# A change to a kernel

A Trainium2 kernel in Tile. Each change is traced through the code before it is run; then its result is given, and at the end why.

## The inputs

From the reference program:

~~~python
kernel_name = 'mk_conv_attn_hybrid_d4_conv_nchw96_1eb0de'
~~~

The reference program's inputs, by name, type and shape:

~~~text
x: float32 [4, 96, 64, 64]
L0_conv_in_norm_g: float32 [96]
L0_conv_in_norm_b: float32 [96]
L0_conv_in_proj_w: float32 [384, 96]
L0_conv_conv_w: float32 [192, 1, 3, 3]
L0_conv_conv_b: float32 [192]
L0_conv_x_proj_w: float32 [4, 38, 192]
L0_conv_dt_w: float32 [4, 192, 6]
L0_conv_dt_b: float32 [4, 192]
L0_conv_A_logs: float32 [768, 16]
L0_conv_Ds: float32 [768]
L0_conv_out_norm_g: float32 [192]
L0_conv_out_norm_b: float32 [192]
L0_conv_out_proj_w: float32 [96, 192]
L1_conv_weight: float32 [96, 96, 3, 3]
L1_conv_bias: float32 [96]
L1_conv_offset_w: float32 [18, 96, 3, 3]
L1_conv_offset_b: float32 [18]
L1_conv_mask_w: float32 [9, 96, 3, 3]
L1_conv_mask_b: float32 [9]
L2_attn_w1: float32 [192, 96]
L2_attn_bn1_gamma: float32 [192]
L2_attn_bn1_beta: float32 [192]
L2_attn_bn1_mean: float32 [192]
L2_attn_bn1_var: float32 [192]
L2_attn_r: float32 [192, 192]
L2_attn_i: float32 [192, 192]
L2_attn_rb: float32 [192]
L2_attn_ib: float32 [192]
L2_attn_w2: float32 [96, 192]
L2_attn_bn2_gamma: float32 [96]
L2_attn_bn2_beta: float32 [96]
L2_attn_bn2_mean: float32 [96]
L2_attn_bn2_var: float32 [96]
L2_ffn_W1: float32 [384, 96]
L2_ffn_b1: float32 [384]
L2_ffn_W2: float32 [96, 384]
L2_ffn_b2: float32 [96]
L3_attn_Wqkv: float32 [96, 288]
L3_attn_bqkv: float32 [288]
L3_attn_Wff: float32 [96, 96]
L3_attn_bff: float32 [96]
L3_ffn_W1: float32 [384, 96]
L3_ffn_b1: float32 [384]
L3_ffn_W2: float32 [96, 384]
L3_ffn_b2: float32 [96]
~~~

## The kernel

This version passes the check below. Parts that the changes do not touch are left out, as marked.

~~~python
from contextlib import ExitStack
import numpy as np
import concourse.bass as bass
import concourse.tile as tile
from concourse import mybir
F32 = mybir.dt.float32
F16 = mybir.dt.float16
BF16 = mybir.dt.bfloat16
F8 = mybir.dt.float8e5
I32 = mybir.dt.int32
U32 = mybir.dt.uint32
AF = mybir.ActivationFunctionType
ALU = mybir.AluOpType
PSUM = bass.MemoryType.PSUM
DRAM = bass.MemoryType.DRAM
B, C, H, W = 4, 96, 64, 64
# ... lines 17 to 19 left out
T = 1024
NT = L // T
CH = 512
NCH = L // CH
# ... lines 24 to 33 left out
def prepare(x, **w):
# ... lines 35 to 86 left out
    om = np.concatenate([ow[0::2], ow[1::2], w["L1_conv_mask_w"].reshape(9, C, 9)])
# ... lines 88 to 136 left out
class Step:
    def __init__(self, work, wait=0.0, holds=0, new=False, takes="", frees=""):
        self.work, self.wait, self.holds, self.new = work, wait, holds, new
        self.takes, self.frees = takes.split(), frees.split()
def cost(pe=0.0, dve=0.0, act=0.0, pool=0.0, **more):
    return Step((pe, dve, act, pool), **more)
def wait(us=0.0, **more):
    return Step((0.0,) * 4, us, **more)
NOTHING = wait()
BLOCKED = object()
PE, DVE, ACT, POOL = range(4)
# ... lines 148 to 151 left out
class Clock:
    def __init__(self):
        self.ends = [0.0] * 4
        self.own = 0.0
# ... lines 156 to 158 left out
    def now(self):
        return max(self.ends[DVE], self.due) if self.own is None else self.own
# ... lines 161 to 163 left out
    def has_room(self, work, ready):
        now = self.now()
        idle = self.idle if self.own is None else self.own
        if self.own is None and work[DVE] and self.beside >= BESIDE:
            return False
        first = next((e for e in (PE, ACT, DVE, POOL) if work[e]), None)
        if ready > (now if first is None else max(self.ends[first], idle)):
            return False
        return all(not w or e <= now + a for w, e, a in zip(work, self.ends, AHEAD))
    def precede(self, work):
        if self.enter and work[DVE] and self.own is None and self.entered + MARGIN <= self.ends[DVE]:
            self.enter()
    def add(self, engine, us, ready):
        self.ends[engine] = max(self.ends[engine], ready) + us
        return self.ends[engine]
    def queue(self, step, ready):
        end = ready
        for engine in (PE, ACT):
            if step.work[engine]:
                end = self.add(engine, step.work[engine], end)
        ends = [end]
        for engine in (DVE, POOL):
            if step.work[engine]:
                ends.append(self.add(engine, step.work[engine], end))
        self.beside += step.work[DVE]
        return max(ends) + step.wait
class Chain:
    def __init__(self, steps, ready):
        self.steps, self.ready = steps, ready
        self.done, self.holds, self.new, self.takes = 0, 0, True, []
        self.kind = steps.gi_code
def pipe(net, chains, width, every=0, lane=None, **tiles):
    chains, active = iter(chains), []
    clock, known, more = net.clock, net.known, True
    end, free = clock.now(), tiles
    while True:
        if more and len(active) < width:
            steps = next(chains, None)
# ... lines 202 to 208 left out
        for n, chain in enumerate(active):
            if chain.new and not net.has_bank(1 + (n > 0 and not active[0].holds)):
                continue
            if any(
                a.done <= chain.done + every
                for a in active[:n]
                if lane is None or (a.kind is lane) == (chain.kind is lane)
            ):
                continue
            if not all(free.get(tag, net.arrived.get(tag, 0)) > 0 for tag in chain.takes):
# ... lines 219 to 224 left out
        for tag in chain.takes:
# ... lines 226 to 234 left out
        for tag in step.frees:
# ... lines 236 to 240 left out
        chain.holds, chain.new, chain.takes = step.holds, step.new, step.takes
        yield None
    yield wait(max(0.0, end - clock.now()))
# ... lines 244 to 247 left out
class Stream:
    def __init__(self, net, work, own=False):
        self.net, self.work, self.ready, self.over, self.piped = net, work, 0.0, False, False
        self.held, self.own = 0, own
    def step(self):
        net = self.net
        net.stream = self
# ... lines 255 to 270 left out
class Net:
    def __init__(self, ctx, tc, ins):
        self.tc, self.nc, self.ins = tc, tc.nc, ins
        nc = self.nc
        self.const = ctx.enter_context(tc.tile_pool(name="const", bufs=1))
        self.dram = ctx.enter_context(tc.tile_pool(name="scratch", bufs=1, space=DRAM))
        self.psum = ctx.enter_context(tc.tile_pool(name="mm", bufs=3, space=PSUM))
# ... lines 278 to 280 left out
        for n in (C, DI):
            t = self.to_row[n] = self.const.tile([128, 65], F32, name=f"to_row{n}")
            nc.vector.memset(t, 0.0)
            nc.vector.memset(t[:, 1:2], 1.0 / n)
        self.eps = self.const.tile([128, 1], F32, name="eps")
        nc.vector.memset(self.eps, 1e-5)
        self.one = self.const.tile([128, 1], F32, name="one")
        nc.vector.memset(self.one, 1.0)
        self.exp_and_log()
        self.sampled = set()
# ... lines 291 to 297 stand in the diff
        self.nc.sync.dma_start(t, src)
        return t
# ... lines 300 to 310 stand in the diff
    def exp_and_log(self):
        self.nc.scalar.preload_act_table_set("natural_log_exp_and_others")
    def in_program_order(self):
        last = {}
        why = mybir.DependencyInfo(mybir.DependencyClass.NoSync, mybir.DependencyReason.DATA)
        for ins in list(self.nc.cur_bb.bb.instructions):
            if not ins.is_executable:
                continue
            if ins.engine in last:
                self.tc.add_manual_dep(ins, last[ins.engine], why, reason="program order")
            last[ins.engine] = ins.name
    def inv_sqrt_steps(self, out, var, tmp, p):
        nc, eps = self.nc, self.eps[:p]
        nc.scalar.activation(out, var, AF.Ln, bias=eps)
        nc.scalar.activation(out, out, AF.Exp, scale=-0.5)
        nc.scalar.activation(tmp, out, AF.Square)
        yield cost(act=1.9)
        nc.vector.scalar_tensor_tensor(tmp, var, eps, tmp, ALU.add, ALU.mult)
        nc.vector.tensor_scalar(tmp, tmp, -0.5, 1.5, ALU.mult, ALU.add)
        nc.vector.tensor_mul(out, out, tmp)
        yield cost(dve=2.2)
# ... lines 332 to 334 left out
    def group_norm_stats(self, x, pool, key, stats, st=None):
        nc = self.nc
        if st is None:
            st = pool.tile([C, NCH, 6], F32, name=f"gnst{key}", tag="gnst")
            for j in range(NCH):
                nc.vector.bn_stats(st[:, j, :], x[:, j * CH : (j + 1) * CH])
# ... lines 341 to 343 left out
        nc.vector.bn_aggr(mv, st)
        yield cost(dve=0.4)
        self.hold(1)
        gm = self.mm(f"gnps{key}", C)
        nc.tensor.matmul(gm[:, 0:1], lhsT=self.grp3, rhs=mv[:, 0:1], start=True, stop=True)
        yield cost(pe=0.3)
# ... lines 350 to 353 left out
        nc.vector.scalar_tensor_tensor(dv[:, 1:2], dv[:, 0:1], dv[:, 0:1], mv[:, 1:2], ALU.mult, ALU.add)
        self.hold(-1)
        yield cost(dve=1.6)
        self.hold(1)
        gv = self.mm(f"gnpv{key}", C)
        nc.tensor.matmul(gv[:, 0:1], lhsT=self.grp3, rhs=dv[:, 1:2], start=True, stop=True)
        yield cost(pe=0.3)
# ... lines 361 to 363 left out
    def centred(self, x, cen, dst, key, pool, bias=None, groups=(0, 1), arriving=False):
        nc = self.nc
        var = self.mm(f"lnv{key}")
        self.hold(1)
        sqs = {}
        def chain(j):
            yield wait(new=True, takes=f"sq x{j}" if arriving else "sq")
            cs = slice(j * CH, (j + 1) * CH)
            pc = self.mm(f"lnc{key}_{j}")
# ... lines 373 to 379 left out
            else:
                nc.scalar.activation(sq, pc, AF.Square, bias=bias)
                nc.scalar.activation(d, view(pc), AF.Identity, bias=bias)
            yield cost(pe=1.1, act=1.2, frees=f"v{j // 4}")
        def sums(r):
            yield wait(takes=f"v{r}")
# ... lines 386 to 393 left out
            yield cost(pe=1.3, frees="sq sq sq sq")
        def chains():
            for r in groups:
                for q in range(4):
                    yield chain(4 * r + q)
                yield sums(r)
        yield from pipe(self, chains(), 5, every=-99, sq=4, v0=-3, v1=-3)
# ... lines 401 to 405 left out
    def spread(self, rstd, j, n, key):
        pb = self.mm(f"lnb{key}_{j}")
        row = self.ident[:, j : j + 1].to_broadcast([128, 128])
# ... lines 409 to 412 left out
class Unit:
    def __init__(self, b, k, step, g, i, q):
# ... lines 415 to 420 left out
        self.key = f"{b}_{k}_{self.j}_{g}_{self.s}"
        self.first_of_block = i == 0 and q == 0
        self.first_of_step = self.first_of_block and g == 0
        self.ts = slice(self.j * T, (self.j + 1) * T)
# ... lines 425 to 427 left out
class Layer0:
    def __init__(self, ctx, net, x1):
        self.net, self.x1 = net, x1
        tc, nc, ins = net.tc, net.nc, net.ins
        wp = ctx.enter_context(tc.tile_pool(name="l0w", bufs=1))
# ... lines 433 to 445 left out
        with tc.tile_pool(name="l0prep", bufs=1) as tp:
# ... lines 447 to 450 left out
            nc.vector.tensor_mul(cw, cw, w_in[:, :256].unsqueeze(1).to_broadcast([C, 9, 256]))
            nc.sync.dma_start(self.wc_d, cw)
        dram = net.dram
        self.u_d = [dram.tile([DI, L], F32, name=f"u{b}") for b in range(B)]
        self.z_d = [dram.tile([DI, L], F32, name=f"z{b}") for b in range(B)]
        self.de_d = [dram.tile([KG, DI, L], F32, name=f"de{b}") for b in range(B)]
        self.du_d = [dram.tile([KG, NCH, DI // 32, 3 * 32, CH], BF16, name=f"du{b}") for b in range(B)]
        self.bc_d = [dram.tile([KG, 2 * NS, L], F32, name=f"bcd{b}") for b in range(B)]
        self.y_d = [dram.tile([KG, DI, L], F32, name=f"y{b}") for b in range(B)]
        self.sp = ctx.enter_context(tc.tile_pool(name="l0s", bufs=2))
# ... lines 461 to 465 left out
    def first(self):
        net = self.net
        tc, nc = net.tc, net.nc
        b = 0
        with tc.tile_pool(name=f"l0u{b}", bufs=1) as up, tc.tile_pool(name=f"l0b{b}", bufs=1) as sm:
# ... lines 471 to 475 left out
            with tc.tile_pool(name=f"l0a{b}", bufs=1) as big, tc.tile_pool(name=f"l0i{b}", bufs=1) as cp:
                pad = big.tile([C, PW, PW], F32, name=f"pad{b}", tag="pad")
                weights = self.conv_weights(b, cp)
# ... lines 479 to 498 left out
    def before(self, b):
        net = self.net
        tc, nc, ins = net.tc, net.nc, net.ins
        with tc.tile_pool(name=f"l0u{b}", bufs=1) as up:
            us = []
            yield from self.inputs(b, up, us)
            with tc.tile_pool(name=f"l0b{b}", bufs=1) as sm:
                xp_a, xp_c = (net.load(q, sm) for q in ("xp_a", "xp_c"))
                dtw = net.load("dtw", sm)
                yield wait(4.0)
                xdbl = {}
                def chains():
                    yield self.projected(b, 0, us, xp_a, xp_c, sm, xdbl, (1, 0))
                    for j in range(NCH):
                        for ks in ((1,), (0, 1), (3,), (2, 3), (0,), (2,)):
                            yield self.steps(b, ks, j, us, dtw, sm, xdbl)
                        if j + 1 < NCH:
                            yield self.projected(b, j + 1, us, xp_a, xp_c, sm, xdbl, (1, 0))
# ... lines 517 to 530 left out
    def inputs(self, b, up, us):
        tc = self.net.tc
        x = self.tokens(b, up, us)
        with tc.tile_pool(name=f"l0a{b}", bufs=1) as big:
            pad = big.tile([C, PW, PW], F32, name=f"pad{b}", tag="pad")
            yield from self.normed_rows(b, x, pad)
            with tc.tile_pool(name=f"l0i{b}", bufs=1) as sm:
                weights = self.conv_weights(b, sm)
                yield wait(4.0)
# ... lines 540 to 543 left out
    def normed_rows(self, b, x, pad):
        net, rows, as_rows = self.net, self.rows, self.as_rows
        tc, nc = net.tc, net.nc
        with tc.tile_pool(name=f"l0n{b}", bufs=2) as sm:
            for edge in (pad[:, 0, :], pad[:, PW - 1, :], pad[:, :, 0], pad[:, :, PW - 1]):
                nc.gpsimd.memset(edge, 0.0)
            yield wait(4.0)
# ... lines 551 to 580 left out
    def conv(self, b, j, pad, us, weights, sm):
        net, rows, as_rows = self.net, self.rows, self.as_rows
# ... lines 583 to 621 left out
        yield cost(pe=2.0, act=3.8)
# ... lines 623 to 626 left out
        yield wait(frees=f"zt c{j}")
    def projected(self, b, j, us, xp_a, xp_c, sm, xdbl, qs, takes=""):
        net = self.net
        nc = net.nc
        cs = slice(j * CH, (j + 1) * CH)
        if takes:
            yield wait(new=True, takes=takes)
# ... lines 634 to 648 left out
    def steps(self, b, ks, j, us, dtw, sm, xdbl):
        net = self.net
# ... lines 651 to 656 left out
        yield wait(new=True, takes="ex lw")
# ... lines 658 to 663 left out
        nc.scalar.activation(ex, ex, AF.Exp, scale=-1.0)
        lw, w1 = tile_of("lw", 2), tile_of("w1", 2)
        nc.scalar.activation(lw, ex, AF.Ln, bias=net.one)
        nc.scalar.activation(w1, ex, AF.Identity, bias=net.one)
        yield cost(pe=2.2 if both else 1.1, act=2.7, holds=1, takes="rl")
        nc.vector.scalar_tensor_tensor(w1, w1, -1.0, ex, ALU.add, ALU.subtract)
        yield cost(dve=0.7, holds=1)
        nc.gpsimd.tensor_sub(lw, lw, w1)
        yield cost(pool=1.3, holds=1)
        nc.vector.scalar_tensor_tensor(pd, pd, 0.0, lw, ALU.max, ALU.add)
        if both and ks[0] % 2 == ks[1] % 2:
            q, xc = ks[0] % 2, us[2]
            own, far = slice(64 * q, 64 * q + 64), slice(64 - 64 * q, 128 - 64 * q)
# ... lines 677 to 691 left out
        yield cost(dve=1.4, holds=1, frees="lw")
        rl = tile_of("rl", 2)
        nc.scalar.copy(rl, pd)
        yield cost(act=0.6)
# ... lines 696 to 698 left out
        yield wait(takes="du", frees="rl")
        du = sm.tile([128, 3, CH], BF16, name=f"du{tk}", tag="du", bufs=2)
        nc.scalar.copy(du[:, 0, :], ex)
        yield cost(act=0.6, new=True)
# ... lines 703 to 706 left out
        yield cost(pe=1.5, act=0.6, holds=1, frees="ex")
# ... lines 708 to 711 left out
        yield cost(pe=0.4, act=0.6)
# ... lines 713 to 717 left out
        yield wait(frees="du")
# ... lines 719 to 777 left out
    def fetch(self, u, before):
# ... lines 779 to 787 left out
            u.state = sp.tile([128, DI // D8], F32, name=f"st{u.key}", tag="st")
# ... lines 789 to 796 left out
        if u.i == 1 and u.s == 1 and (k == 0 or u.back):
            add = u.sums["add"] = sp.tile([128, CH], F32, name=f"ad{u.key}", tag="ad", bufs=1)
# ... lines 799 to 805 left out
    def ring(self, name, n, dtype=F32):
        return self.sp.tile([128, T], dtype, name=name, tag="da", bufs=12)[:, :n]
# ... lines 808 to 824 left out
        self.net.nc.scalar.activation(u.da, u.da, AF.Exp, scale=self.al[:, a : a + 1])
# ... lines 826 to 842 left out
    def recur(self, u, free):
# ... lines 844 to 846 left out
        first = 0.0 if u.step == 0 else u.state[:, u.n : u.n + 1]
# ... lines 848 to 850 left out
    def weigh(self, u):
        if u.step < NT - 1:
            last = 0 if u.back else T - 1
# ... lines 854 to 861 left out
            py = u.sums["py"] = self.ps.tile([128, CH], F32, name=f"py{u.key}", tag="py")
# ... lines 863 to 866 left out
                    nc.tensor.matmul(py[qs], lhsT=m[:, qs], rhs=u.sums["add"], start=True, stop=False)
        py = u.sums["py"]
# ... lines 869 to 878 left out
    def settle(self, u):
        u.sums["yb"] = self.sp.tile([128, CH], F32, name=f"yb{u.key}", tag="yb", bufs=1)
# ... lines 881 to 890 left out
    def behind(self, b, x1=None, st=None):
        net = self.net
        tc, nc, ins = net.tc, net.nc, net.ins
        HB = 2
        while not all((b, 3, j) in self.summed for j in range(NT)):
            yield BLOCKED
        with (
            tc.tile_pool(name=f"l0o{b}", bufs=1, side="right") as big,
            tc.tile_pool(name=f"l0c{b}", bufs=2, side="right") as op,
        ):
# ... lines 901 to 903 left out
            for j0 in range(NCH - HB, -1, -HB):
                rows = H // 2 if x1 is None else H // 4
                if (j0 + HB) * NR % rows == 0:
# ... lines 907 to 913 left out
                    yield wait(4.0)
                while not all((b, 2, j * CH // T) in self.summed for j in range(j0, j0 + HB)):
                    yield BLOCKED
                ends = b == B - 1 and j0 == 0
# ... lines 918 to 920 left out
                var = net.mm(f"va{b}_{j0}")
                key = f"o{b}_{j0}"
                def centred(i):
# ... lines 924 to 930 left out
                    yield wait(5.0)
# ... lines 932 to 934 left out
                    yield cost(pool=3.1 * (not ends), dve=1.4 * ends, new=True)
                    for g, (o, c0, n) in enumerate(((ca, 0, 128), (cc, 128, D2))):
                        pc = net.mm(f"pc{g}{b}_{j}")
# ... lines 938 to 953 left out
                        yield cost(pe=1.1, new=True)
                yield from pipe(self.net, (centred(i) for i in range(HB)), 2)
# ... lines 956 to 962 left out
                def gated(i):
# ... lines 964 to 975 left out
                    for o, n, z, vg, vb in parts:
                        o = o[:, i, :]
                        nc.scalar.activation(o, o, AF.Identity, scale=net.vec(vg, n), bias=net.vec(vb, n))
# ... lines 979 to 986 left out
                    yield cost(pool=2.6 * (not ends), dve=1.4 * ends, new=True)
                    po = net.mm(f"po{b}_{j}")
# ... lines 989 to 997 left out
                    else:
                        nc.vector.bn_stats(st[:, j, :], xr)
                        yield cost(dve=1.4)
                yield from pipe(self.net, (gated(i) for i in range(HB)), 2)
def plain_rows(x, j):
    return x[:, j * CH : (j + 1) * CH].rearrange("p (h w) -> p h w", w=W)
class Layer1:
    def __init__(self, ctx, net, x1, x2):
        self.net, self.x1, self.x2 = net, x1, x2
# ... lines 1007 to 1009 left out
    def cleared(self):
        tc, nc = self.net.tc, self.net.nc
        with tc.tile_pool(name="l1z", bufs=1, side="right") as zp:
# ... lines 1013 to 1015 left out
            for v in self.views:
                for lo in (0, GW - 2):
                    nc.sync.dma_start(v[lo : lo + 2].rearrange("y x d -> x y d"), zero)
                    yield wait(6.0)
                    nc.sync.dma_start(v[:, lo : lo + 2], zero)
                    yield wait(6.0)
    def image(self, b, l0, ctx):
        net = self.net
        tc, nc = net.tc, net.nc
        last = b == B - 1
        if not last:
            yield from l0.behind(b)
        with ExitStack() as own:
            if last:
                kept = ctx.enter_context(tc.tile_pool(name=f"l1x{b}", bufs=1, side="right"))
                x = kept.tile([C, L], F32, name=f"x1_{b}", tag="x")
                st = kept.tile([C, NCH, 6], F32, name=f"gnst1_{b}", tag="gnst")
                yield from l0.behind(b, x, st)
            ix = own.enter_context(tc.tile_pool(name=f"l1i{b}", bufs=1, side="right"))
            idx = ix.tile([128, 288], U32, name=f"idx{b}", tag="idx")
            wt = ix.tile([128, 288, 4], F32, name=f"wt{b}", tag="wt")
            if last:
                slot = l0.wide(f"om{b}")
# ... lines 1039 to 1049 stand in the diff
                        ("over", one, 576, 288),
                        ("fr", two, 0, 288),
                        ("mask", two, 288, 144),
                        ("my0", two, 432, 144),
                        ("my1", two, 576, 144),
                        ("ind", two, 720, 144),
                    ):
                        parts[name] = tile[:, at : at + n]
                    parts["whole"] = l0.ring(f"whole{key}", 288, I32)
                    parts["rest"] = parts["over"]
                    yield from self.positions(key, lambda name, *_: parts[name], om, base, idx, wt, 16 * h, 16)
                    if h:
                        net.arrived["half"] = 1
                yield from self.offsets(b, x, st, om, place_of, l0)
            else:
                x = None
                with tc.tile_pool(name=f"l1o{b}", bufs=1, side="right") as keep:
                    om = keep.tile([128, 32, 27], F32, name=f"om{b}", tag="om")
                    yield from self.offsets(b, None, None, om, None, l0)
                    with tc.tile_pool(name=f"l1p{b}", bufs=1, side="right") as pp:
                        base = net.load("base", pp)
                        yield wait(4.0)
# ... lines 1072 to 1074 left out
                        yield from self.positions(f"{b}", arr, om, base, idx, wt, 0, 32)
            net.sampling_last = b == B - 1
            if b == B - 1:
                net.last_image = x
            yield from self.sample(b, x, idx, wt, l0, place_of if last else None)
        net.sampled.add(b)
    def offsets(self, b, x, st, om, place_of, l0):
        net = self.net
        tc, nc = net.tc, net.nc
        deep, pair = 1 if place_of is None else 4, [None]
        with tc.tile_pool(name=f"l1a{b}", bufs=1, side="right") as pre:
# ... lines 1086 to 1092 left out
            yield wait(3.0)
            stats = []
            yield from net.group_norm_stats(x, pre, f"1_{b}", stats, st)
            mean, rstd = stats
            nmr = pre.tile([C, 1], F32, name=f"nmr{b}", tag="nmr")
            nc.vector.scalar_tensor_tensor(nmr, mean, -1.0, rstd, ALU.mult, ALU.mult)
            yield cost(dve=0.2)
            v = self.views[b % 2]
            def filled(j):
                nc.scalar.activation(Layer0.rows(pad, j), plain_rows(x, j), AF.Identity, scale=rstd, bias=nmr)
                yield cost(act=0.8)
            yield from pipe(net, (filled(j) for j in range(NCH)), 2)
            def table(jj):
                yield wait(new=True, takes="pix")
                if place_of is None:
                    pix = pre.tile([128, 8, C], F32, name=f"pix{b}_{jj}", tag="pix")
                else:
                    pix = l0.ring(f"pix{b}_{jj}", 8 * C).rearrange("p (q c) -> p q c", c=C)
                for h in range(2):
                    pt = net.mm(f"pt{b}_{jj}_{h}")[:, : 4 * C].rearrange("p (q c) -> p q c", c=C)
# ... lines 1113 to 1123 left out
                    yield cost(pe=0.9, act=0.5, new=h == 0)
# ... lines 1125 to 1130 left out
                yield wait(frees="pix")
            def chunk(j):
                r0 = j * NR
                yield wait(new=True, takes="po")
                po = net.mm(f"po{b}_{j}")
# ... lines 1136 to 1147 left out
                yield cost(pe=0.8, holds=1, takes="oc")
                if place_of is None:
                    oc = pre.tile([128, CH], F32, name=f"oc{b}_{j}", tag="oc")
                else:
                    if j % 2 == 0:
                        pair[0] = l0.ring(f"oc{b}_{j}", 2 * CH)
                    oc = pair[0][:, j % 2 * CH : (j % 2 + 1) * CH]
                nc.scalar.activation(oc, po, AF.Identity, bias=net.vec(V_OMB))
                yield cost(act=0.7, new=True, frees="po")
                pm = net.mm(f"pm{b}_{j}")[:, : 4 * 27].rearrange("p (q c) -> p q c", c=27)
                for q in range(4):
                    nc.tensor.matmul(
                        pm[:, q, :], lhsT=oc[:, 128 * q : 128 * q + 128], rhs=net.add4, start=True, stop=True
                    )
                nc.scalar.copy(om[:, 4 * j : 4 * j + 4, :], pm)
                yield cost(pe=0.8, act=0.3, frees=f"oc om{2 * j // NCH}")
            def chains():
                for jj in range(NCH // 2):
                    yield table(jj)
                for j in range(NCH):
# ... lines 1168 to 1174 stand in the diff
        om, idx, wt = om[:, t0 : t0 + nt], idx[:, n0 : n0 + n], wt[:, n0 : n0 + n]
        share = 1.0 if nt == 32 else 0.6
# ... lines 1177 to 1184 stand in the diff
            om[:, :, 0:18].rearrange("p t (s k) -> p s t k", s=2),
# ... lines 1186 to 1192 stand in the diff
        nc.vector.tensor_copy(low, whole)
        yield cost(dve=1.7 * share)
        over = arr("over", 2 * n)
        nc.vector.tensor_tensor(over, low, pos, ALU.is_gt)
        nc.vector.tensor_sub(low, low, over)
        yield cost(dve=2.2 * share)
        fr = arr("fr", 2 * n)
        nc.vector.tensor_sub(fr, pos, low)
        rest = arr("rest", 2 * n)
        nc.vector.tensor_scalar(rest, fr, -1.0, 1.0, ALU.mult, ALU.add)
        yield cost(dve=1.7 * share)
        ind = arr("ind", n)
        nc.vector.scalar_tensor_tensor(ind, low[:, :n], float(GW), low[:, n:], ALU.mult, ALU.add)
        nc.vector.tensor_scalar_add(idx, ind, float(2 * GW + 2))
        yield cost(dve=1.4 * share)
        for dy, wy in enumerate((rest, fr)):
            my = arr(f"my{dy}", n)
            nc.vector.tensor_mul(my, mask, wy[:, :n])
            for dx, wx in enumerate((rest, fr)):
                nc.vector.tensor_mul(wt[:, :, 2 * dy + dx], my, wx[:, n:])
            yield cost(dve=2.5 * share)
    def sample(self, b, x, idx, wt, l0, place_of):
        net = self.net
        tc, nc = net.tc, net.nc
        with tc.tile_pool(name=f"l1g{b}", bufs=1, side="right") as gp:
            last = b == B - 1
            if last:
                wdc = l0.wide(f"wdc{b}")[:C, : 9 * 128].rearrange("p (k c) -> p k c", c=128)
# ... lines 1221 to 1224 left out
            def rows_of(j):
                if last:
                    parts = [l0.ring(f"st{b}_{j}_{q}", 3 * 256)[:C] for q in range(3)]
                    return [p.rearrange("p (k t) -> p k t", t=256) for p in parts]
                st = gp.tile([C, 9, 256], F32, name=f"st{b}_{j}", tag="st")
                return [st[:, 3 * q : 3 * q + 3] for q in range(3)]
            def taps(t, k0):
                yield wait(takes="g half" if last and t >= 16 else "g")
                key = f"{b}_{t}_{k0}"
# ... lines 1234 to 1239 stand in the diff
                        out=g[:, k, :],
                        out_offset=None,
# ... lines 1242 to 1249 stand in the diff
                        n = 9 * t + k0 + k
                        nc.scalar.activation(pixel, pixel, AF.Identity, scale=wt[:, n, c : c + 1])
# ... lines 1252 to 1264 stand in the diff
                corners = 1 if added else 4
                pt = net.mm(f"ps{key}", C)[:, : 3 * 128].rearrange("p (k t) -> p k t", t=128)
                for k in range(3):
                    for c in range(corners):
                        nc.tensor.matmul(
                            pt[:, k, :],
                            lhsT=g[:, k, c * C : (c + 1) * C],
                            rhs=net.ident,
                            is_transpose=True,
# ... lines 1274 to 1276 left out
                nc.scalar.copy(st[k0 // 3][:, :, 128 * q : 128 * q + 128], pt)
                yield cost(pe=0.4 if added else 1.3, act=0.5, new=True, frees="g")
                if q == 0 or k0 < 6:
                    return
                if last:
                    xr = xo = x[:, cs]
# ... lines 1283 to 1285 left out
                po = net.mm(f"pd{b}_{j}")[:, :256]
                for k in range(9):
                    nc.tensor.matmul(po, lhsT=wdc[:, k, :], rhs=st[k // 3][:, k % 3, :], start=(k == 0), stop=(k == 8))
                    if k % 3 == 2:
                        over = k == 8
                        yield cost(pe=1.4, holds=1, takes="xo" if over else "", frees="st" if over else "")
                if not last:
                    xo = gp.tile([C, 256], F32, name=f"xo1_{b}_{j}", tag="xo")
                nc.vector.scalar_tensor_tensor(xo, po[:C], net.vec(V_L1B, C), xr, ALU.add, ALU.add)
                yield cost(dve=0.5)
                if not last:
                    nc.sync.dma_start(self.x2[b][:, cs], xo)
                elif j % 2:
                    net.arrived[f"x{j // 2}"] = 1
                yield wait(frees="xo")
            def chains():
                if last:
                    yield place_of(1)
# ... lines 1304 to 1310 stand in the diff
        self.net = net
        wp = ctx.enter_context(tc.tile_pool(name="l2w", bufs=1))
        self.dft1, self.idft1 = (net.load(q, wp) for q in ("dft1", "idft1"))
        self.rbib = wp.tile([65, DI], F32, name="rbib")
        for q in range(2):
            nc.sync.dma_start(self.rbib[64 * q : 64 * q + 1], ins["rbib"][q : q + 1])
        self.w1 = wp.tile([C + 1, DI], F32, name="w1e")
        nc.sync.dma_start(self.w1[:C], ins["w1"])
        self.rows = wp.tile([128, DI], F32, name="rows")
        for q in range(2):
# ... lines 1321 to 1324 left out
    def prepare(self, tp):
        net = self.net
# ... lines 1327 to 1333 left out
        yield wait(6.0)
# ... lines 1335 to 1343 left out
        yield cost(dve=1.6)
# ... lines 1345 to 1350 left out
        yield cost(dve=1.6)
    def one_matrix(self, d, matrix, key):
        nc = self.net.nc
        def chain(c0):
            pt = self.net.mm(f"f{key}_{c0}").rearrange("p (c j) -> p c j", j=64)
# ... lines 1356 to 1368 left out
        yield from pipe(self.net, (chain(c0) for c0 in range(0, C, 8)), 2)
    def run(self, b, t):
        net = self.net
        tc, nc = net.tc, net.nc
        with tc.tile_pool(name=f"l2b{b}", bufs=1) as big:
            tl = big.tile([C + 1, L], F32, name=f"tl{b}", tag="tl")
            nc.gpsimd.memset(tl[C:], 1.0)
            with tc.tile_pool(name=f"l2n{b}", bufs=2) as pool:
                if b == B - 1:
# ... lines 1378 to 1382 left out
            with tc.tile_pool(name=f"l2s{b}", bufs=2) as pool:
                for g in range(2):
                    yield from self.half(f"{b}_{g}", g, tv, t, pool, pool)
    def half(self, key, g, tv, t, pool, big):
        net = self.net
# ... lines 1388 to 1390 left out
        rows = self.rows[:, ch].unsqueeze(1).to_broadcast([128, 4, C])
        def hidden(m):
            pt = net.mm(f"h{key}_{m}")[:, : 4 * C].rearrange("p (q c) -> p q c", c=C)
# ... lines 1394 to 1403 left out
            nc.vector.scalar_tensor_tensor(d[:, m : m + 4, :], pt, 0.0, rows, ALU.max, ALU.mult)
            if m == 0:
                for p in (0, 64):
                    first = d[p : p + 1, 0, :]
                    nc.vector.tensor_add(first, first, self.rbib[p : p + 1, ch])
            yield cost(dve=0.6)
        yield from pipe(self.net, (hidden(m) for m in range(0, 64, 4)), 3)
        yield from self.one_matrix(d, self.dft1, f"1_{key}")
        def second(k):
            m2 = pool.tile([128, 4, 128], F32, name=f"m2{key}_{k}", tag="m2", bufs=4)
            nc.sync.dma_start(m2, net.ins["dft2"][:, k : k + 4, :])
            yield wait(5.0, new=True)
            pt = net.mm(f"zp{key}_{k}")[:, : 4 * C].rearrange("p (q c) -> p q c", c=C)
# ... lines 1417 to 1420 left out
        yield from pipe(self.net, (second(k) for k in range(0, 64, 4)), 4)
        yield from self.one_matrix(d, self.idft1, f"2_{key}")
        to = t.rearrange("c (n1 n2) -> c n2 n1", n2=64)
        def last(m):
            m2 = pool.tile([128, 8, 64], F32, name=f"i2{key}_{m}", tag="m2", bufs=4)
            nc.sync.dma_start(m2, net.ins["idft2"][:, m : m + 8, :])
            yield wait(5.0, new=True, takes="yt")
            pt = net.mm(f"yp{key}_{m}", C).rearrange("p (q k) -> p q k", k=64)
# ... lines 1429 to 1432 left out
            yield cost(pe=1.7, act=0.6, new=True)
            po = net.mm(f"o{key}_{m}").rearrange("p (q k) -> p q k", k=64)
            nc.tensor.matmul(po, lhsT=self.w2[:, g, :], rhs=yt, start=True, stop=True)
            yield cost(pe=1.15, holds=1, frees="yt")
            nc.vector.tensor_add(to[:, m : m + 8, :], to[:, m : m + 8, :], po[:C])
            yield cost(dve=1.25)
        yield from pipe(self.net, (last(m) for m in range(0, 64, 8)), 4, yt=2)
def normed(net, t, tl, key, pool, groups=(0, 1), arriving=False):
# ... lines 1441 to 1446 left out
        yield cost(pe=1.2, holds=1)
        net.nc.vector.tensor_mul(tl[:C, cs], tl[:C, cs], pb)
        yield cost(dve=0.7)
    yield from pipe(net, (chain(j) for j in chunks(groups)), 3)
def chunks(groups):
    return [4 * r + q for r in groups for q in range(4)]
class Ffn:
    def __init__(self, ctx, net, n, b1, b2):
        nc, tc = net.nc, net.tc
        self.net, self.n = net, n
        wp = ctx.enter_context(tc.tile_pool(name=f"f{n}w", bufs=1))
# ... lines 1458 to 1464 left out
    def prepare(self, tp):
        net, n = self.net, self.n
        w1, w2 = net.load(f"f{n}w1", tp), net.load(f"f{n}w2", tp)
        yield wait(6.0)
        net.nc.gpsimd.tensor_copy(self.w1, w1, saturate=False)
        net.nc.gpsimd.tensor_copy(self.w2, w2, saturate=False)
        yield cost(pool=1.5)
    def run(self, b, t, groups=(0, 1), side="left"):
        net, n = self.net, self.n
        tc, nc = net.tc, net.nc
        b = f"{b}_{groups[0]}"
        with (
            tc.tile_pool(name=f"fb{n}_{b}", bufs=1, side=side) as big,
            tc.tile_pool(name=f"fs{n}_{b}", bufs=2, side=side) as pool,
        ):
            tl = big.tile([C, L], F32, name=f"fl{n}_{b}", tag="tl")
            yield from normed(net, t, tl, f"f{n}_{b}", pool, groups)
            def chunk(j):
                yield wait(takes="xq")
# ... lines 1484 to 1528 left out
class LinearAttention:
    def __init__(self, ctx, net):
        self.net = net
        wp = ctx.enter_context(net.tc.tile_pool(name="l3w", bufs=1))
        self.wkv, self.wqT, self.wff, self.heads = (net.load(q, wp) for q in ("wkv", "wqT", "wff", "heads"))
    def run(self, b, t, groups=(0, 1), side="left", shared=None):
        net = self.net
        tc, nc = net.tc, net.nc
        key = f"{b}_{groups[0]}"
        with (
            tc.tile_pool(name=f"l3b{key}", bufs=1, side=side) as big,
            tc.tile_pool(name=f"l3s{key}", bufs=2, side=side) as pool,
        ):
# ... lines 1542 to 1566 left out
            yield from pipe(self.net, (gram(j) for j in js), 3)
            if shared is None:
                shared = {}
            sums = shared[groups[0]] = pool.tile([C + 1, C + 1], F32, name=f"gr{key}", tag="gr")
            nc.vector.tensor_copy(sums, pg)
            net.hold(-1)
            yield cost(dve=0.3)
            if len(groups) == 1:
                while len(shared) < 2:
                    yield BLOCKED
                if groups[0] == 0:
                    nc.vector.tensor_add(sums, sums, shared[1])
                    yield cost(dve=0.3)
            if groups[0] == 0:
                pk = net.mm(f"pk{b}", C + 1)[:, :C]
                nc.tensor.matmul(pk, lhsT=sums, rhs=self.wkv[:, :C], start=True, stop=True)
# ... lines 1583 to 1585 left out
                pa = net.mm(f"pa{b}", C)[:, :C]
# ... lines 1587 to 1590 left out
            if groups[0] == 0:
                p1 = net.mm(f"p1{b}", C)[:, :128]
# ... lines 1593 to 1596 left out
                p2 = net.mm(f"p2{b}", C + 1)[:, :128]
# ... lines 1598 to 1604 left out
            def chunk(j):
                cs = slice(j * CH, (j + 1) * CH)
                po = net.mm(f"p3{b}_{j}")
                nc.tensor.matmul(po, lhsT=m2, rhs=tl[:, cs], start=True, stop=True)
                yield cost(pe=1.0, holds=1)
                nc.vector.scalar_tensor_tensor(t[:, cs], po[:C], net.vec(V_BFF, C), t[:, cs], ALU.add, ALU.add)
                yield cost(dve=0.8)
            yield from pipe(self.net, (chunk(j) for j in chunks(groups)), 3)
# ... lines 1613 to 1615 left out
class Layers23:
    def __init__(self, ctx, net, x2, out):
        self.net, self.x2, self.out = net, x2, out
        self.ffn2 = Ffn(ctx, net, 2, V_F2B1, V_F2B2)
        self.ffn3 = Ffn(ctx, net, 3, V_F3B1, V_F3B2)
        self.attn = LinearAttention(ctx, net)
        self.fourier = Fourier(ctx, net)
    def prepare(self):
        with self.net.tc.tile_pool(name="l23t", bufs=1) as tp:
            for layer in (self.ffn2, self.ffn3, self.fourier):
                yield from layer.prepare(tp)
    def image(self, b):
        net = self.net
        while b not in net.sampled if b < B - 1 else net.last_image is None:
            yield BLOCKED
        with net.tc.tile_pool(name=f"t{b}", bufs=1) as tp:
            if b < B - 1:
                t = tp.tile([C, L], F32, name=f"t{b}", tag="t")
                net.nc.sync.dma_start(t, self.x2[b])
                yield wait(4.0)
# ... lines 1636 to 1638 left out
            if b < B - 1:
# ... lines 1640 to 1653 left out
            halves = [Stream(net, half(0, "left"), own=True), Stream(net, half(1, "right"))]
# ... lines 1655 to 1658 left out
    net.x1 = x1
def layer1(net, x1, x2):
    net.x2 = x2
def layers23(net, x2, out):
    with ExitStack() as ctx:
        l0 = Layer0(ctx, net, net.x1)
        l1 = Layer1(ctx, net, net.x1, x2)
        def ends():
            yield from l0.first()
            l23 = Layers23(ctx, net, x2, out)
            yield from l23.prepare()
            yield from l0.before(1)
            yield from l0.before(2)
            yield from l0.before(3)
            for b in range(B):
                yield from l23.image(b)
        def middle():
            while not l0.scanned[1]:
                yield BLOCKED
            yield from l1.cleared()
            for b in range(B):
                yield from l1.image(b, l0, ctx)
        streams = net.streams = [Stream(net, ends(), own=True), Stream(net, middle())]
        clock = net.clock
        def go():
            if clock.own is not None and not net.sampling_last:
                return any(stream.step() for stream in streams[::-1])
            return any([stream.step() for stream in (streams if net.sampling_last else streams[::-1])])
        def alone():
            if clock.own is None:
                clock.own = max(clock.ends)
            if not go():
                clock.own += 0.5
        for goes in l0.scan():
            if not goes:
                alone()
                continue
            if clock.own is not None:
                clock.due = max(clock.due, clock.own + PACE)
                clock.idle = max(clock.idle, clock.due)
                clock.own = None
# ... lines 1700 to 1706 stand in the diff
def kernel(**inputs):
    import concourse.bacc as bacc
    from concourse.bass_utils import run_bass_kernel_spmd
    arrays = {f"in_{n}": v for n, v in prepare(**{n: np.asarray(v) for n, v in inputs.items()}).items()}
    nc = bacc.Bacc("TRN2", target_bir_lowering=False, num_devices=1)
    ins = {
        n[3:]: nc.dram_tensor(n, v.shape, mybir.dt.from_np(v.dtype), kind="ExternalInput").ap()
        for n, v in arrays.items()
    }
    out = nc.dram_tensor("out_0", (B, C, L), F32, kind="ExternalOutput").ap()
    with tile.TileContext(nc) as tc, ExitStack() as ctx:
        net = Net(ctx, tc, ins)
        between = ctx.enter_context(tc.tile_pool(name="between", bufs=1, space=DRAM))
        x1 = between.tile([B, C, L], F32, name="x1")
        x2 = between.tile([B, C, L], F32, name="x2")
# ... lines 1722 to 1725 left out
    return r.results[0]["out_0"].reshape(B, C, H, W)
~~~

## The check

Each version is built for the chip and then run in the instruction-level simulator with its race detector on. The run must end, and the outputs must be finite and agree with the reference within bounds. A version can fail by a data race, a semaphore race, a deadlock, NaN or inf, wrong values, a read of memory that it has not written, or a refusal by the build. The simulator fills memory that was never written with NaN and refuses most reads of bytes that still belong to an earlier tile. Tile gives a tile its slot at its first write; tiles of one tag take their slots in the order in which the code first writes them, while other ready work may be reordered; a deadlock over slots is found when the kernel is built.

## Change 1, to the kernel above

~~~diff
--- before.py
+++ after.py
@@ -291,7 +291,7 @@
         self.sampling_last = False
         self.arrived, self.last_image = {}, None
         self.clock, self.known, self.streams, self.stream = Clock(), {}, [], None
-        self.own_banks = None
+        self.own_banks, self.turn = None, 0
     def load(self, name, pool, tag=None):
         src = self.ins[name]
         t = pool.tile(list(src.shape), F32, name="w_" + name, tag=tag or "w_" + name)
@@ -300,11 +300,15 @@
     def vec(self, col, n=128, p0=0):
         return self.vecs[p0 : p0 + n, col : col + 1]
     def mm(self, name, p=128):
-        own = self.own_banks and self.stream.own
-        return (self.own_banks if own else self.psum).tile([128, CH], F32, name=name, tag="mm")[:p]
+        if not (self.own_banks and self.stream.own):
+            return self.psum.tile([128, CH], F32, name=name, tag="mm")[:p]
+        self.turn += B - 1 in self.sampled
+        if self.turn % 5 in (1, 2):
+            return self.sums.tile([128, CH], F32, name=name, tag="acc")[:p]
+        return self.own_banks.tile([128, CH], F32, name=name, tag="mm")[:p]
     def has_bank(self, n=1):
         if self.own_banks:
-            return self.stream.held + n <= (5 if self.stream.own else 3)
+            return self.stream.held + n <= (5 if self.stream.own and B - 1 in self.sampled else 3)
         return sum(stream.held for stream in self.streams) + n <= 3
     def hold(self, n):
         self.stream.held += n
@@ -1039,11 +1043,19 @@
                 om = slot[:, : 32 * 27].rearrange("p (t k) -> p t k", k=27)
                 base = slot[:, 32 * 27 : 32 * 27 + 576].rearrange("p (s n) -> p s n", s=2)
                 nc.sync.dma_start(base, net.ins["base"])
+                second = l0.ring(f"fr{b}_1", T)
+                def mask_of():
+                    yield wait(takes="om1")
+                    self.masked(om[:, 16:], second[:, 288 : 288 + 144])
+                    yield cost(act=3.0)
                 def place_of(h):
+                    if h is None:
+                        yield from mask_of()
+                        return
                     yield wait(takes=f"om{h}" if h == 0 else "")
                     key = f"{b}_{h}"
                     parts = {}
-                    one, two = l0.ring(f"pos{key}", T), l0.ring(f"fr{key}", T)
+                    one, two = l0.ring(f"pos{key}", T), second if h else l0.ring(f"fr{key}", T)
                     for name, tile, at, n in (
                         ("pos", one, 0, 288),
                         ("low", one, 288, 288),
@@ -1168,7 +1180,12 @@
                     yield chunk(j)
                     if place_of is not None and j == 3:
                         yield place_of(0)
+                    if place_of is not None and j == 7:
+                        yield place_of(None)
             yield from pipe(net, chains(), 4, every=-99, oc=min(deep, 2), pix=deep, po=min(deep, 2), om0=-3, om1=-3)
+    def masked(self, om, mask):
+        self.net.nc.scalar.activation(mask.rearrange("p (t k) -> p t k", k=9), om[:, :, 18:27], AF.Sigmoid)
+        self.net.exp_and_log()
     def positions(self, key, arr, om, base, idx, wt, t0, nt):
         nc = self.net.nc
         n0, n = 9 * t0, 9 * nt
@@ -1177,8 +1194,8 @@
         def v4(a):
             return a.rearrange("p (s t k) -> p s t k", s=2, k=9)
         mask = arr("mask", n)
-        nc.scalar.activation(mask.rearrange("p (t k) -> p t k", k=9), om[:, :, 18:27], AF.Sigmoid)
-        self.net.exp_and_log()
+        if t0 == 0:
+            self.masked(om, mask)
         pos = arr("pos", 2 * n)
         nc.vector.tensor_add(
             v4(pos),
@@ -1186,7 +1203,7 @@
             base[:, :, n0 : n0 + n].rearrange("p s (t k) -> p s t k", k=9),
         )
         nc.vector.tensor_scalar(pos, pos, -2.0, float(H), ALU.max, ALU.min)
-        yield cost(dve=1.3 * share, act=3.0)
+        yield cost(dve=1.3 * share, act=3.0 * (t0 == 0))
         whole = arr("whole", 2 * n, I32)
         nc.vector.tensor_copy(whole, pos)
         low = arr("low", 2 * n)
@@ -1234,6 +1251,7 @@
                 j, q = divmod(t, 2)
                 cs = slice(j * 256, (j + 1) * 256)
                 g = gp.tile([128, 3, 4 * C], F32, name=f"g{key}", tag="g", bufs=6)
+                added = net.own_banks is not None
                 for k in range(3):
                     n = 9 * t + k0 + k
                     nc.gpsimd.indirect_dma_start(
@@ -1242,8 +1260,7 @@
                         in_=self.tables[b % 2],
                         in_offset=bass.IndirectOffsetOnAxis(ap=idx[:, n : n + 1], axis=0),
                     )
-                    yield cost(pool=1.5, wait=7.0 * (k == 2))
-                added = net.own_banks is not None
+                    yield cost(pool=1.5, wait=7.0 * (k == 2), takes='sum' if added and k == 2 else '')
                 for k in range(0 if added else 3):
                     for c in range(4):
                         pixel = g[:, k, c * C : (c + 1) * C]
@@ -1252,13 +1269,22 @@
                     if k < 2:
                         yield cost(act=0.7)
                 if added:
-                    weights = wt[:, 9 * t + k0 : 9 * t + k0 + 3, :].unsqueeze(3).to_broadcast([128, 3, 4, C])
-                    pixels = g.rearrange("p k (c d) -> p k c d", c=4)
-                    nc.vector.tensor_mul(pixels, pixels, weights)
-                    nc.vector.tensor_add(g[:, :, : 2 * C], g[:, :, : 2 * C], g[:, :, 2 * C :])
-                    nc.vector.tensor_add(g[:, :, :C], g[:, :, :C], g[:, :, C : 2 * C])
+                    acc = net.sums.tile([128, CH], F32, name=f"acc{key}", tag="acc")
+                    acc = acc[:, : 3 * C].rearrange("p (k d) -> p k d", d=C)
+                    for k in range(3):
+                        n = 9 * t + k0 + k
+                        nc.scalar.activation(acc[:, k, :], g[:, k, :C], AF.Identity, scale=wt[:, n, 0:1])
+                    yield cost(act=1.1)
+                    for c in range(1, 4):
+                        for k in range(3):
+                            n = 9 * t + k0 + k
+                            pixel = g[:, k, c * C : (c + 1) * C]
+                            to = g[:, k, :C] if c == 3 else acc[:, k, :]
+                            nc.vector.scalar_tensor_tensor(
+                                to, pixel, wt[:, n, c : c + 1], acc[:, k, :], ALU.mult, ALU.add
+                            )
                 first = q == 0 and k0 == 0
-                yield cost(dve=2.6 * added, act=0.7 * (not added), new=True, takes="st" if first else "")
+                yield cost(dve=2.4 * added, act=0.7 * (not added), new=True, takes="st" if first else "", frees="sum" if added else "")
                 if first:
                     sts[j] = rows_of(j)
                 st = sts[j]
@@ -1304,7 +1330,7 @@
                 for t in range(4 * NCH):
                     for k0 in (0, 3, 6):
                         yield taps(t, k0)
-            yield from pipe(self.net, chains(), 8, lane=taps.__code__, g=6, st=1 + last, xo=1 + last)
+            yield from pipe(self.net, chains(), 8, lane=taps.__code__, g=6, st=1 + last, xo=1 + last, sum=2)
 class Fourier:
     def __init__(self, ctx, net):
         tc, nc, ins = net.tc, net.nc, net.ins
@@ -1700,7 +1726,8 @@
             while go():
                 pass
         l0.banks.close()
-        net.own_banks = ctx.enter_context(net.tc.tile_pool(name="own", bufs=5, space=PSUM))
+        net.own_banks = ctx.enter_context(net.tc.tile_pool(name="own", bufs=3, space=PSUM))
+        net.sums = ctx.enter_context(net.tc.tile_pool(name="sums", bufs=2, space=PSUM))
         while not all(stream.over for stream in streams):
             alone()
         net.in_program_order()
~~~

### Trace

1. Hunks in order.
 - `Net.__init__`: adds `turn = 0`.
 - `mm`: an own stream draws from `own_banks` (tag mm), or from `sums` (tag acc) when `turn % 5 in (1, 2)`. `turn` grows only once `B - 1 in self.sampled`.
 - `has_bank`: the own limit is 3 before that point and 5 after.
 - `place_of`: `second`, a ring tile (tag da), is created early; `mask_of` writes columns 288..431; `h is None` selects it.
 - `chains` in `offsets`: yields `place_of(None)` after chunk 7.
 - `masked`/`positions`: the Sigmoid moves out when `t0 != 0`.
 - `taps`: `added` is read earlier; there is a new `sum` token; the blend goes through a PSUM tile `acc` on ScalarE and VectorE.
 - `pipe`: gains `sum=2`.
 - End: own 5 banks become own 3 plus sums 2.

2. PSUM total. A [128, 512] fp32 tile is 2048 bytes, one bank. `mm` has 3, own 3, sums 2: 8 of 8, as 3 + 5 was before. `l0.banks.close()` still comes first. `net.sums` is assigned on the line after `own_banks`, with no yield between, so no tap can see `own_banks` set and `sums` missing.

3. New operands in `taps`. `nc.scalar.activation(acc[:, k, :], g[:, k, :C], ..., scale=wt[:, n, 0:1])` reads SBUF and writes fp32 PSUM with a [128, 1] scale, legal for ScalarE. The VectorE step has `pixel` in SBUF, `acc` in PSUM and a scalar pointer. The Trainium skill's PSUM page allows at most one PSUM tensor input per VectorE instruction and does not count pointer scalars, so one is within the rule. Outputs are fp32, 4-byte.

4. Values for one tap group, t=0, k0=0. n is 0, 1, 2.
 - ScalarE: acc[k] = g[k, 0:96] * wt[n, 0].
 - c=1: acc[k] += g[k, 96:192] * wt[n, 1].
 - c=2: acc[k] += g[k, 192:288] * wt[n, 2].
 - c=3: `to = g[:, k, :C]` receives g[k, 288:384] * wt[n, 3] + acc[k].
 
 The overwritten columns 0:96 were read only by the ScalarE pass, which the acc chain precedes. The transposes use `corners = 1`, thus g[k, 0:96]. The sum matches the removed multiply and two adds up to rounding order. All 3*96 = 288 columns of acc used are written before VectorE reads them. For t=31, k0=6, n is 285..287, inside 288.

5. Does acc race between ScalarE and VectorE in one bank? Both touch the same tile, so Tile orders them through its recorded accesses; two acc tiles are two banks. Collision closes.

6. Can taps wait for ever over acc slots? A step's `takes` goes into `chain.takes` for the next step: `chain.holds, chain.new, chain.takes = step.holds, step.new, step.takes`. The third gather's yield takes `sum` before the ScalarE pass; the VectorE yield frees it. With 2 tokens, group 3 creates acc only after group 1's VectorE reads are emitted. The guard `a.done <= chain.done + every` keeps taps of one lane strictly in order, so group 1 always takes first. Two slots, two tokens: no cycle.

7. `added` moved ahead of the gathers. Could a chain straddle the opening of `own_banks`? It then keeps `added = False`: takes '' and frees "", scales four corners on ScalarE and uses `corners = 4`. Each chain is self-consistent.

8. Mask write. NCH = 8. om1 starts at -3; chunks 4..7 each free `om{2 * j // NCH}` = om1, giving 1 after chunk 7. `mask_of` takes om1, so its Sigmoid is emitted after the copy `om[:, 4 * j : 4 * j + 4, :]` for j = 7. Input `om[:, 16:]` is 16 tiles by 9 columns = 144; output `second[:, 288:432]` is 144. In `place_of(1)`, `two` is `second` and the table row `("mask", two, 288, 144)` names the same bytes. `positions` with t0=16 skips `masked` and multiplies by that mask; `offsets` has ended before `sample` starts, so the write precedes. `place_of(0)` has t0=0, and the whole-image call passes 0, so both still compute their mask.

9. `place_of(None)` returns before `key`, `parts` and `net.arrived["half"]`. The guard `half` therefore still opens only after the second positions pass. No early read of idx or wt.

10. Ring slots. `second` gets its slot at its Sigmoid, not at creation. Live about then: pix up to 4, oc pairs about 2, pos/fr/whole of half 0 = 3, second 1: about 10 of 12. In sampling: second, pos1, whole1 and st 3 * 2 = 9, with half 0's tiles read by instructions already emitted. The last image follows `behind`, which waits for all sums of b=3, so scan tiles do not add new demands. Some ring code is left out, but nothing printed overfills it.

11. `mm` before sampling ends. turn stays 0 and 0 % 5 is 0, so own streams use the 3 own banks while acc alone uses sums. `has_bank` caps at 3 to match. Does a cap of 3 starve any own chain? The other half runs the same code under 3 already, as `5 if own else 3` shows.

12. `mm` after `sampled.add(3)`. The sample pipe has emitted everything, so all acc reads are already emitted when turn becomes 1. Turns 1, 2 go to sums, 3, 4, 5 to own, 6, 7 to sums. Five slots by count, but split: can a persistent tile break the rotation? Take `var` on turn 1 in sums. One slot is left there, so turns 6 and 7 share it: the matmul of 7 waits on the read of 6. In `centred` the matmul and the ScalarE reads of `pc` sit in one step, so the read of 6 is emitted before 7. In `normed` and the attention `chunk`, the VectorE read comes a step later, but `every=0` keeps chains in order, so no read of the same pipe ahead of 6's needs turn 7. PE waits, VectorE likely advances.

13. Take `var` in own at the transition. Turns 3, 4, 5 then share two slots; 5 waits on the read of 3, needing no later matmul in those printed chains. Two long-held accumulators in sums at once could close a cycle. `centred` holds one (`var`), the gram loop holds one (`pg`, released by `hold(-1)`), and these follow one another within a stream; the second half is not own and uses `psum`. The FFN chunk lines are left out, so a tile there held across further matmuls cannot be excluded.

14. Matmul groups through the shared sums banks open with `start=True` in the printed lines, and VectorE or ScalarE writes leave the bits alone, as the Trainium skill's PSUM page states. The old acc data cannot enter a sum.

15. Weighing. The riskiest new access is an own-stream matmul into a sums bank after sampling, likely closed by `self.turn += B - 1 in self.sampled` and the in-order reads of the printed chains. The remaining doubt is a slot deadlock in the unprinted FFN chain. The early mask write is closed by `takes="om1"`. The forecast is that the version passes, with a deadlock as the alternative.

Verdict before the run: it passes the check (chance of passing: 73 in 100).

### Result

The version passed the check. It also gave the right result on a Trainium2 chip.

## Why change 1 passed

A near version deadlocked:

~~~text
DeadlockException: Deadlock detected!
Tile g3_11_6_51491 (needed by I-51494, InstDMACopy from kernel.py::1256) is waiting for a slot of tag 'g' of pool 'l1g3' (bufs=6); all of that tag's slots are held by g3_10_0_51230, g3_10_3_51261, g3_10_6_51293, g3_11_0_51348, g3_11_3_51423, g3_9_6_51203.
Tile acc3_10_6_51455 (needed by I-51456, InstActivation from kernel.py::1276) is waiting for a slot of tag 'acc' of pool 'sums' (bufs=2); all of that tag's slots are held by acc3_10_0_51373, acc3_10_3_51407.
[cut]
~~~

From that version to this one:

~~~diff
--- before.py
+++ after.py
@@ -304,5 +304,5 @@
             return self.psum.tile([128, CH], F32, name=name, tag="mm")[:p]
         self.turn += B - 1 in self.sampled
-        if self.turn % 5 > 2:
+        if self.turn % 5 in (1, 2):
             return self.sums.tile([128, CH], F32, name=name, tag="acc")[:p]
         return self.own_banks.tile([128, CH], F32, name=name, tag="mm")[:p]
@@ -1252,4 +1252,5 @@
                 cs = slice(j * 256, (j + 1) * 256)
                 g = gp.tile([128, 3, 4 * C], F32, name=f"g{key}", tag="g", bufs=6)
+                added = net.own_banks is not None
                 for k in range(3):
                     n = 9 * t + k0 + k
@@ -1260,6 +1261,5 @@
                         in_offset=bass.IndirectOffsetOnAxis(ap=idx[:, n : n + 1], axis=0),
                     )
-                    yield cost(pool=1.5, wait=7.0 * (k == 2))
-                added = net.own_banks is not None
+                    yield cost(pool=1.5, wait=7.0 * (k == 2), takes='sum' if added and k == 2 else '')
                 for k in range(0 if added else 3):
                     for c in range(4):
@@ -1285,5 +1285,5 @@
                             )
                 first = q == 0 and k0 == 0
-                yield cost(dve=2.4 * added, act=0.7 * (not added), new=True, takes="st" if first else "")
+                yield cost(dve=2.4 * added, act=0.7 * (not added), new=True, takes="st" if first else "", frees="sum" if added else "")
                 if first:
                     sts[j] = rows_of(j)
@@ -1331,5 +1331,5 @@
                     for k0 in (0, 3, 6):
                         yield taps(t, k0)
-            yield from pipe(self.net, chains(), 8, lane=taps.__code__, g=6, st=1 + last, xo=1 + last)
+            yield from pipe(self.net, chains(), 8, lane=taps.__code__, g=6, st=1 + last, xo=1 + last, sum=2)
 class Fourier:
     def __init__(self, ctx, net):
~~~

The easiest place to break is the two-bank `acc` tag. ScalarE writes a group's `acc` in one step, VectorE reads it in a later one, and up to 8 chains run at once.

The near version had no token: its third-gather step took nothing. Its message shows it. `acc3_10_6_51455`, needed by ScalarE's I-51456, waits while `acc3_10_0_51373` and `acc3_10_3_51407` hold both slots. `g3_11_6_51491` waits behind six held `g` tiles. Likely, since the rest is cut, the VectorE reads that would release an `acc` stood behind work that itself waited on ScalarE instructions queued after I-51456. The engines' queues are kept in program order.

Here the third gather yields `takes='sum' if added and k == 2 else ''`, the VectorE step has `frees="sum" if added else ""`, and the pipe has `sum=2`. A third group's ScalarE pass is emitted only after an earlier group's VectorE reads. `added` had to move above the gathers so that the yield can use it. The rule, from the code and the message: with the engines' queues kept in program order, emit no more tiles of a tag than its slots before the reads that free them, if those reads can stand behind work that waits on instructions queued after the waiting write. The changed `turn % 5` test does not bear on it: before `B - 1 in self.sampled`, `turn` is 0 and both forms choose `own_banks`.

The trace in hindsight. Step 6 decided it: two slots, two tokens and in-order taps. That is the line the near version lacked.

Step 11 is false in part: "The other half runs the same code". `if groups[0] == 0:` gives the `pk` and `p1` matmuls to the own half alone, so the other half's limit of 3 did not prove those. The result settles that doubt. Step 4 words one order backwards: the ScalarE pass that reads columns 0:96 comes before the VectorE chain on `acc`, whose `c == 3` step overwrites them; its conclusion stands.

The counts recheck: 8 banks, n 285 to 287 at t=31, `om1` from -3 to 1 over four chunks, 10 of 12 ring tiles.

Steps 10 and 13 rested partly on left-out lines (ring users, FFN chunk). The pass settles that Tile found no slot deadlock there.

To carry over. When a pipelined chain gains a tile written in one step and read in a later one, check that the pipe's width, or a token taken before the first write and freed after the last read, admits no more chains than the tag has slots.
